# A change to a kernel

A Trainium2 kernel in raw Bass. Each change is traced through the code before it is run; then its result is given, and at the end why.

## The inputs

From the reference program:

~~~python
kernel_name = 'mk_xattn_ffn_d2_seqx_r4_fa2ed1'
~~~

The reference program's inputs, by name, type and shape:

~~~text
x: float32 [4, 1024, 256]
ctx_768: float32 [4, 77, 192]
mask_BxS2_bk0: bool [4, 77]
mask_BxS2_bf1: bool [4, 77]
L0_xattn_ln_x_g: float32 [192]
L0_xattn_ln_x_b: float32 [192]
L0_xattn_ln_l_g: float32 [256]
L0_xattn_ln_l_b: float32 [256]
L0_xattn_qn_g: float32 [64]
L0_xattn_kn_g: float32 [64]
L0_xattn_Wq: float32 [256, 256]
L0_xattn_Wkv: float32 [512, 192]
L0_xattn_Wlkv: float32 [512, 256]
L0_xattn_Wo: float32 [256, 256]
L0_xattn_bo: float32 [256]
L0_ffn_router_w: float32 [8, 256]
L0_ffn_w1: float32 [8, 1024, 256]
L0_ffn_b1: float32 [8, 1024]
L0_ffn_w2: float32 [8, 256, 1024]
L0_ffn_b2: float32 [8, 256]
L1_xattn_Wq: float32 [256, 256]
L1_xattn_Wk: float32 [192, 256]
L1_xattn_Wv: float32 [192, 256]
L1_xattn_Wo: float32 [256, 256]
L1_ffn_gate_w: float32 [256, 8]
L1_ffn_w1: float32 [8, 256, 512]
L1_ffn_w2: float32 [8, 256, 512]
L1_ffn_w3: float32 [8, 512, 256]
~~~

## The kernel

This version passes the check below. Parts that the changes do not touch are left out, as marked.

~~~python
from contextlib import ExitStack
import concourse.bass as bass
from concourse import mybir
F32 = mybir.dt.float32
F16 = mybir.dt.float16
I32 = mybir.dt.int32
U32 = mybir.dt.uint32
U8 = mybir.dt.uint8
ALU = mybir.AluOpType
ACT = mybir.ActivationFunctionType
AX = mybir.AxisListType
P = 128
B = 4
S = 1024
T = B * S // P
TB = S // P
D = 256
DC = 192
M = 77
# ... lines 20 to 22 left out
MASKED = -1e30
# ... lines 24 to 27 left out
E = 8
# ... lines 29 to 32 left out
class Mem:
    def __init__(self, nc, stack):
        self.nc, self.stack, self.own = nc, stack, []
    def sb(self, name, shape, dt=F32):
        return self.stack.enter_context(self.nc.sbuf_tensor(name, shape, dt))
    def ps(self, name, shape, dt=F32):
        return self.stack.enter_context(self.nc.psum_tensor(name, shape, dt))
    def sem(self, name):
        handle = self.nc.alloc_semaphore(name=name)
        self.own.append(handle)
        return handle
# ... lines 44 to 49 left out
def setup(nc, mem, g):
    g.x = mem.sb("x_sb", [P, T, D])
    g.ident = mem.sb("ident", [P, P])
    g.ident16 = mem.sb("ident16", [P, P], F16)
    g.ones = mem.sb("ones", [P, P])
    g.neghalf = mem.sb("neghalf", [P, 64])
    g.ctxT = mem.sb("ctxT", [P, 2, B, MP])
    g.stats = mem.sb("stats", [P, T, 6])
    g.mean = mem.sb("mean", [P, T])
    g.rstd = mem.sb("rstd", [P, T])
    g.gain = mem.sb("gain", [P, HD0])
    g.shift = mem.sb("shift", [P, B + 1])
    g.expert = mem.sb("expert", [1, NT], I32)
    g.slot_token = mem.sb("slot_token", [P, NT * C], U32)
    g.slot_weight = mem.sb("slot_weight", [P, NT * C])
    g.cleared = mem.sem("cleared")
    g.marked = mem.sem("marked")
# ... lines 67 to 81 stand in the diff
        ve = m.sb("ve_c", [M, B])
        rstd = m.sb("rstd_c", [M, B])
# ... lines 84 to 99 left out
        v_step, p_step = m.sem("c_v_step"), m.sem("c_p_step")
        t_done, ev, kv_done, sq_done = m.sem("c_t_done"), m.sem("c_ev"), m.sem("c_kv"), m.sem("c_sq")
        x_step, ld_next = m.sem("c_x"), m.sem("ld_next")
        hi_done, kt_done, kt_ev = m.sem("c_hi"), m.sem("c_ktd"), m.sem("c_ktev")
# ... lines 104 to 153 left out
        def _(pool):
            pool.memset(g.blank[:], 0.0).then_inc(g.marked, 1)
            pool.memset(g.ident[:], 0.0).then_inc(p_step, 1)
            pool.memset(g.ident16[:], 0.0).then_inc(p_step, 1)
            pool.memset(g.ones[:], 1.0).then_inc(g.consts, 1)
            pool.memset(g.neghalf[:], -0.5).then_inc(g.consts, 1)
            pool.wait_ge(p_step, 2)
# ... lines 161 to 163 left out
            pool.wait_ge(g.consts, 4)
            pool.wait_ge(v_step, 9)
# ... lines 166 to 173 stand in the diff
        def _(dve):
            def token_rows(t0, t1):
                if t0 == 0:
                    dve.wait_ge(g.x_in, 16 * B)
                for t in range(t0, t1):
                    dve.bn_stats(g.stats[:, t, :], g.x[:, t, :]).then_inc(x_step, 1)
            dve.wait_ge(ld_ctx, 16)
            for b in range(B):
                dve.bn_stats(stats[:, b, :], ctx[:, b, :]).then_inc(v_step, 1)
            dve.wait_ge(v_step, 4)
            for b in range(B):
                dve.bn_aggr(mv[:, b, :], stats[:, b, :]).then_inc(v_step, 1)
            dve.wait_ge(v_step, 8)
            dve.tensor_scalar(ve[:], mv[:, :, 1], LN_EPS, None, ALU.add).then_inc(v_step, 1)
            dve.wait_ge(p_step, 3)
            for b in range(B):
                dve.tensor_scalar(zc[:, b, :], ctx[:, b, :], mv[:, b, 0:1], rstd[:, b:b + 1],
                                  ALU.subtract, ALU.mult).then_inc(v_step, 1)
            token_rows(0, T // 2)
            dve.wait_ge(sq_done, 1)
            dve.tensor_reduce(ss[:], sq[:].rearrange("p b (h d) -> p (b h) d", d=HD0), AX.X,
                              ALU.add).then_inc(v_step, 1)
            dve.wait_ge(v_step, 14)
# ... lines 197 to 203 stand in the diff
                              kv[:, :, 0:D].rearrange("p b (h d) -> p b h d", d=HD0),
                              rn[:].rearrange("p (b h o) -> p b h o", b=B, o=1).to_broadcast([M, B, H0, HD0]),
                              ALU.mult).then_inc(v_step, 1)
            dve.wait_ge(ld_g, 16 * 7)
            dve.scalar_tensor_tensor(g.gain[:], gq[:], SCALE0, gk[:], ALU.mult, ALU.mult).then_inc(v_step, 1)
            dve.wait_ge(v_step, 17)
            dve.tensor_reduce(gabs[:], g.gain[:], AX.X, ALU.max, apply_absolute_value=True).then_inc(v_step, 1)
            dve.wait_ge(v_step, 18)
            dve.tensor_scalar(g.shift[:, B:B + 1], gabs[:], -float(HD0), None, ALU.mult).then_inc(v_step, 1)
            dve.tensor_scalar(g.shift[0:M, 0:B], mask[:], 1.0, -MASKED, ALU.subtract, ALU.mult).then_inc(v_step, 1)
            dve.wait_ge(v_step, 20)
            dve.tensor_scalar(g.shift[0:M, 0:B], g.shift[0:M, 0:B], g.shift[0:M, B:B + 1], None,
                              ALU.add).then_inc(v_step, 1)
            dve.wait_ge(hi_done, 1)
# ... lines 218 to 220 left out
        def _(pe):
# ... lines 222 to 238 left out
            pe.wait_ge(hi_done, 1)
            pe.wait_ge(v_step, 22)
            t16 = tr[:].bitcast(F16)
            for n in range(2):
                for h in range(B * H0):
# ... lines 244 to 265 stand in the diff
    STEPS = UNITS * KT
    EACH = TB * B // E
    with ExitStack() as st:
# ... lines 269 to 287 left out
        lo = m.ps("lower_banks", [P, 4, 512])
        mid = m.ps("middle_banks", [P, 2, 512])
        hi = m.ps("upper_banks", [P, 2, 512])
# ... lines 291 to 297 left out
        py = hi[:, 1, :].rearrange("p (c d) -> p c d", c=2)
        def y_bank(i):
            return py if i < 3 else pden.rearrange("p (c d) -> p c d", c=2)
        z_done, t1_done, e1_done, mm_done = m.sem("l_z"), m.sem("l_t1"), m.sem("l_e1"), m.sem("l_mm")
        sq_done, v_ev, ss_done, rn_done, qk_done = m.sem("l_sq"), m.sem("l_v"), m.sem("l_ss"), m.sem("l_rn"), m.sem("l_qk")
        hi_done, lo_done, t3_done, e3_act, e3_dve = m.sem("l_hi"), m.sem("l_lo"), m.sem("l_t3"), m.sem("l_e3a"), m.sem("l_e3v")
# ... lines 304 to 306 left out
        o_done, y_done, x_done, st_done = m.sem("a_o"), m.sem("a_y"), m.sem("a_x"), m.sem("a_st")
# ... lines 308 to 312 left out
        def _(sp):
            sp.wait_ge(g.marked, 1)
            for spare, done in zip(g.spare, w_kept):
# ... lines 316 to 321 stand in the diff
                sp.dma_start(raw[:, j % 2:j % 2 + 1, :].rearrange("p o (k n) -> p (o k) n", k=fetched.shape[1]), fetched
                             ).then_inc(w_ld[j % 2], 16)
# ... lines 324 to 327 left out
            def x_rows(b):
                sp.wait_ge(x_done, UNITS * (b + 1))
                sp.dma_start(g.rows[0][b * S:(b + 1) * S, :].rearrange("(t p) d -> p t d", p=P),
                             g.x[:, b * TB:(b + 1) * TB, :]).then_inc(g.x_home, 16)
            fetch(0)
            fetch(1)
            for j in range(TB * B):
                keep(j)
                if j + 2 < TB * B:
                    fetch(j + 2)
# ... lines 338 to 344 stand in the diff
            return P if k < TB else M
        LAG = 4
        def pipeline(stages):
            for s in range(-1, TB + LAG):
# ... lines 349 to 534 left out
        def sum_up(dve, b, n):
# ... lines 536 to 543 left out
            else:
                dve.wait_ge(acc_done, TB * (UNITS * b + u) + k - 1)
                r = rows(k)
                dve.tensor_tensor(acc[0:r, u % 2], acc[0:r, u % 2], pr[0:r, n % 4], ALU.add).then_inc(acc_done, 1)
        @block.gpsimd
        def _(pool):
            def root(t, i):
                pool.wait_ge(ss_done, 2 * t + 2)
                pool.tensor_tensor(rn[:, i, :], ss[:, i, :], g.neghalf[:, 0:2 * H0], ALU.pow).then_inc(rn_done, 1)
                pool.wait_ge(z_done, t + 1)
                xt = g.x[:, bass.ds(t, 1), :].rearrange("p o d -> p (o d)")
                pool.tensor_tensor(xt, xt, bo[:], ALU.add).then_inc(bo_done, 1)
            with pool.Fori(0, B) as b:
                pool.wait_ge(mm_done, b * TB + 1)
                pool.tensor_copy(cshift[:], g.shift[0:M, bass.ds(b, 1)]).then_inc(vc_done, 1)
                pool.tensor_copy(v[0:M, TB, :], g.vctx[:, bass.ds(b, 1), :].rearrange("p o d -> p (o d)")).then_inc(vc_done, 1)
# ... lines 560 to 565 stand in the diff
                t, i = first + l, l % 2
                if l >= 2:
                    dve.wait_ge(t1_done, t - 1)
                dve.tensor_scalar(z[:, i:i + 1, :], g.x[:, bass.ds(t, 1), :], g.mean[:, bass.ds(t, 1)],
                                  g.rstd[:, bass.ds(t, 1)], ALU.subtract, ALU.mult).then_inc(z_done, 1)
            def sums(first, l):
                t, i = first + l, l % 2
                dve.wait_ge(sq_done, t + 1)
                dve.tensor_reduce(ss[:, i, :], sq[:, i, :].rearrange("p (h d) -> p h d", d=HD0), AX.X,
                                  ALU.add).then_inc(ss_done, 1)
                dve.wait_ge(ss_done, 2 * t + 1)
                dve.tensor_scalar(ss[:, i, :], ss[:, i, :], 1.0 / HD0, RMS_EPS ** 2, ALU.mult, ALU.max).then_inc(ss_done, 1)
# ... lines 578 to 603 left out
            def residual(b, half):
                dve.wait_ge(bo_done, TB * b + TB)
                for r in range(2):
# ... lines 607 to 609 left out
                    dve.tensor_tensor(xt, xt, y_bank(i), ALU.add).then_inc(x_done, 1)
                    dve.wait_ge(x_done, UNITS * b + i + 1)
                    for c in range(2):
                        t = bass.ds(b * TB + 2 * i + c, 1)
                        dve.bn_stats(g.stats[:, t, :], g.x[:, t, :]).then_inc(st_done, 1)
            def weight_low(b, q):
                dve.wait_ge(w_hi, TB * b + q + 1)
                dve.scalar_tensor_tensor(split[:, q % 2, 1, :], raw[:, q % 2, :], WS, split[:, q % 2, 0, :],
                                         ALU.mult, ALU.subtract).then_inc(w_lo, 1)
            def body(b, more):
                first = b * TB
# ... lines 621 to 626 stand in the diff
                    if u > 0 and k == 2:
# ... lines 628 to 632 left out
                if more:
# ... lines 634 to 640 left out
            dve.wait_ge(st_done, T)
# ... lines 642 to 644 left out
C = 2
NT = (2 * B * S + E * (C * P - 1)) // (C * P)
SLOTS = NT * C * P
# ... lines 648 to 653 stand in the diff
    first = 0
    for home in g.homes:
# ... lines 656 to 662 stand in the diff
    SETS = COLS // WAYS
# ... lines 664 to 678 stand in the diff
        ecol = m.sb(nm("ecol"), [P, NT])
        lanes = m.sb(nm("lanes"), [P, P])
        blocks = m.sb(nm("blocks"), [P, NT * C])
# ... lines 682 to 706 stand in the diff
        def _(sp):
            def store(b):
# ... lines 709 to 715 stand in the diff
                if 1 + b < AHEAD:
                    bring_home(sp, g, layer, 1 + b)
            sp.wait_ge(stored, 16 * B)
# ... lines 719 to 728 stand in the diff
                    (rev[:], [[-1, E]], E, 0), (tiles[:], [[1, NT], [0, E]], 0, 0), (lanes[:], [[1, P]], 0, 0),
                    (blocks[:], [[P, NT * C]], 0, 0), (spare[:], [[0, NT], [P, C]], B * S, 1),
                    (ids[:], [[0, 2], [P, T]], -B * S, 1)):
                pool.iota(out, pattern=pattern, base=start, channel_multiplier=by_row,
# ... lines 733 to 739 stand in the diff
                    pe.wait_ge(ev, t - 1)
                for k in range(2):
                    last = pe.transpose(pz[t % 2][:, k, :], z[:, t % R, k * P:(k + 1) * P], g.ident[:])
                last.then_inc(t_done, 1)
            def logits(t):
                pe.wait_ge(ev, t + 1)
                for k in range(2):
                    last = pe.matmul(plg[:, t * E:(t + 1) * E], zTs[:, t % 2, k, :], gw[:, k, :],
                                     start=(k == 0), stop=(k == 1))
                last.then_inc(lg_done, 1)
            turn(0)
            for t in range(1, T):
# ... lines 752 to 762 stand in the diff
                    pe.wait_ge(lane_dve if n % 2 else lane_act, n // 2 + 1)
                    pe.wait_ge(block_done, 2 * n + 2)
                pe.matmul(pinv[:, 0:2 * NT * C], lane_hot[n % 2][:, w, :], block_hot[n % 2][:, w].rearrange("p h n -> p (h n)"),
                          start=(c == 0), stop=(c == COLS - 1)).then_inc(inv_done, 1)
        @block.scalar
        def _(act):
            def copy_out(t):
                act.wait_ge(t_done, t + 1)
                if t >= 2:
                    act.wait_ge(lg_done, t - 1)
                act.copy(zTs[:, t % 2], pz[t % 2][:, 0:2, :]).then_inc(ev, 1)
            def token_high(t):
# ... lines 775 to 788 stand in the diff
                for w in range(WAYS):
                    c = n * WAYS + w
                    last = act.activation(apart[:, w, :], lanes[:], ACT.Abs,
                                          bias=lane[:].rearrange("p k t -> p (k t)")[:, c:c + 1])
                last.then_inc(apart_done, 1)
                act.wait_ge(apart_done, n // 2 + 1)
# ... lines 795 to 802 stand in the diff
        def _(dve):
            def center(t):
                if t >= R:
                    dve.wait_ge(t_done, t - R + 1)
                dve.tensor_scalar(z[:, t % R, :], g.x[:, t, :], g.mean[:, t:t + 1], g.rstd[:, t:t + 1],
                                  ALU.subtract, ALU.mult).then_inc(z_done, 1)
            def token_low(t):
# ... lines 810 to 886 stand in the diff
            def per_lane(x, width):
                return x[:].rearrange("p (o n) -> p o n", o=1).to_broadcast([P, WAYS, width])
            def same_block(n):
                if n >= 2:
                    dve.wait_ge(inv_done, WAYS * (n - 1))
                dve.tensor_tensor(block_hot[n % 2][:, :, 0, :], per_lane(blocks, NT * C), per_column(block_of, n, NT * C),
                                  ALU.is_equal).then_inc(same_done, 1)
                if n % 2:
                    dve.tensor_tensor(lane_hot[1][:], per_lane(lanes, P), per_column(place, n, P), ALU.is_equal
# ... lines 896 to 909 stand in the diff
            step(dve.tensor_copy(g.expert[:], ecol[0:1, :]))
# ... lines 911 to 919 stand in the diff
    NU = 8
# ... lines 921 to 924 left out
    SPLIT = 1 + KINDS * E // 2
    with ExitStack() as st:
        m = Mem(nc, st)
        nm = g.name
        zt = m.sb(nm("zt"), [P, 2, C, 2 * D], F16)
        zTs = m.sb(nm("zTt"), [P, 2, 4, C * P], F16)
        h32 = m.sb(nm("h32"), [P, 2, 2, C * P])
        gt = m.sb(nm("g32"), [P, 2, 2, C * P]) if layer else None
# ... lines 933 to 940 left out
        py = [m.ps(nm(f"pyt{i}"), [P, 2, D]) for i in range(C)]
        ld = [m.sem(nm(f"zld{i}")) for i in range(2)]
# ... lines 943 to 953 left out
        hi_done, lo_done, dn_done, yev = m.sem(nm("hid")), m.sem(nm("lod")), m.sem(nm("dn")), m.sem(nm("yev"))
# ... lines 955 to 1073 left out
        def steps(eng, body):
# ... lines 1075 to 1091 left out
        def _(act):
            if layer == 0:
                act.wait_ge(w_kept[0], 16)
            def body(i, s, early):
# ... lines 1096 to 1111 left out
                def high(q):
# ... lines 1113 to 1118 left out
                    src = gt if layer else h32
# ... lines 1120 to 1127 left out
        def _(dve):
# ... lines 1129 to 1133 left out
            def hidden(i, s, early):
# ... lines 1135 to 1146 left out
                src = gt if layer else h32
# ... lines 1148 to 1151 left out
            def result(i, s, half, early):
# ... lines 1153 to 1158 left out
                for c in range(C):
                    share = g.slot_weight[:, bass.ds(C * i + c, 1)]
# ... lines 1161 to 1200 left out
def attention1_context(nc, g, a, at):
    with ExitStack() as st:
        m = Mem(nc, st)
        wk = m.sb("wk1", [P, 2, D])
# ... lines 1205 to 1213 left out
        ld, pool_done, mm_done, v_step, v_ev = m.sem("k_ld"), m.sem("k_pool"), m.sem("k_mm"), m.sem("k_v"), m.sem("k_vev")
# ... lines 1215 to 1256 left out
        def _(dve):
# ... lines 1258 to 1262 left out
            for hg in range(2):
                dve.scalar_tensor_tensor(kT[:, hg].rearrange("p b m -> p (b m)"), pk[:, hg, 0:B * M], SCALE1,
                                         mask[:].rearrange("p b m -> p (b m)"), ALU.mult, ALU.mult).then_inc(v_step, 1)
            dve.wait_ge(v_step, 4)
            dve.wait_ge(pool_done, 3)
            dve.tensor_reduce(odd[:], own[:].rearrange("p (r o) -> p o r", o=2), AX.X, ALU.add).then_inc(v_step, 1)
            dve.wait_ge(v_step, 5)
            for b in range(B):
                for hg in range(2):
                    dve.tensor_tensor(at.k[:, b, hg], kT[:, hg, b:b + 1, :].to_broadcast([P, 2, M]),
                                      odd[:].rearrange("p (o n) -> p o n", n=1).to_broadcast([P, 2, M]),
                                      ALU.mult).then_inc(kbd_done, 1)
            dve.wait_ge(kbd_done, 2 * B)
def attention1(nc, g, at):
    R = 4
# ... lines 1278 to 1283 stand in the diff
        zT = m.sb("zT1", [P, 2, P])
        qT = m.sb("qT1", [P, 2, P])
        s = m.sb("s1", [P, SLOT, H1, M])
        mx = m.sb("mx1", [P, SLOT, H1])
        sm = m.sb("sm1", [P, SLOT, H1])
# ... lines 1289 to 1293 left out
        stats = m.sb("stats1", [P, R, 6])
        mv = m.sb("mv1", [P, R, 2])
        ve = m.sb("ve1", [P, R])
        rstd = m.sb("rstd1", [P, R])
# ... lines 1298 to 1301 left out
        z_done, t_done, zT_ev, q_done, q_ev = (m.sem("b_" + n) for n in ("z", "t", "zTev", "q", "qev"))
        s_done, add_done, max_done, sub_done, e_done = (m.sem("b_" + n) for n in ("s", "add", "max", "sub", "e"))
        sum_done, r_done, n_done = (m.sem("b_" + n) for n in ("sum", "r", "n"))
        pt_done, pt_ev, v_done, o_done, o_ev, y_done, x_done, st_done = (
            m.sem("b_" + n) for n in ("pt", "ptev", "v", "o", "oev", "y", "x", "st"))
        seen, agg_done, ve_done, root_done = (m.sem("b_" + n) for n in ("seen", "agg", "ve", "root"))
        k_done = m.sem("b_k")
        ld = [m.sem(f"b_ld{i}") for i in range(2)]
        recycle(nc, g, m)
        block = st.enter_context(nc.Block())
        def steps(eng, body):
# ... lines 1313 to 1318 left out
            for c in range(head, 2 * TB + LAG + 2):
                body((B - 2) * TB, B - 2, c, lambda x: x < 2 * TB)
        @block.sync
        def _(sp):
            src = g.rows[0][0:B * S, :].rearrange("(t p) d -> p t d", p=P)
            for r in range(2):
                sp.dma_start(g.x[:, r:r + 1, :], src[:, r:r + 1, :]).then_inc(ld[r], 16)
            with sp.Fori(1, T // 2) as n:
                for r in range(2):
                    sp.wait_ge(ld[r], 16 * n)
                    sp.dma_start(g.x[:, bass.ds(2 * n + r, 1), :], src[:, bass.ds(2 * n + r, 1), :]).then_inc(ld[r], 16)
            for r in range(2):
                sp.wait_ge(ld[r], 16 * (T // 2))
            for b in range(B):
                sp.wait_ge(x_done, TB * (b + 1))
                sp.dma_start(g.rows[1][b * S:(b + 1) * S, :].rearrange("(t p) d -> p t d", p=P),
                             g.x[:, b * TB:(b + 1) * TB, :]).then_inc(g.x_home, 16)
        @block.tensor
        def _(pe):
            def body(base, b0, c, live):
                if live(c):
# ... lines 1340 to 1342 left out
                    pe.wait_ge(z_done, t + 1)
# ... lines 1344 to 1346 left out
                d = c - LAG
# ... lines 1348 to 1399 left out
        def _(act):
            def body(base, b0, c, live):
# ... lines 1402 to 1426 left out
                if live(c - 2):
                    i, t = (c - 2) % SLOT, base + c - 2
                    act.wait_ge(sub_done, t + 1)
                    act.activation(s[:, i], s[:, i], ACT.Exp).then_inc(e_done, 1)
            steps(act, body)
        def per_key(x):
            return x.rearrange("p (h o) -> p h o", o=1).to_broadcast([P, H1, M])
# ... lines 1434 to 1439 stand in the diff
                    pool.tensor_tensor(rstd[:, i:i + 1], ve[:, i:i + 1], g.neghalf[:, 0:1], ALU.pow).then_inc(root_done, 1)
                d = c - LAG
                if live(c - 3):
                    i = (c - 3) % SLOT
                    pool.wait_ge(r_done, base + c - 2)
                    pool.tensor_tensor(s[:, i], s[:, i], per_key(rs[:, i, :]), ALU.mult).then_inc(n_done, 1)
                if live(c - 1):
                    i = (c - 1) % SLOT
                    pool.wait_ge(max_done, base + c)
                    pool.tensor_tensor(s[:, i], s[:, i], per_key(mx[:, i, :]), ALU.subtract).then_inc(sub_done, 1)
            steps(pool, body)
        @block.vector
        def _(dve):
            def center(base, c):
# ... lines 1454 to 1456 left out
                i = c % R
                dve.wait_ge(root_done, t + 1)
                dve.tensor_scalar(z[:, c % 2:c % 2 + 1, :], g.x[:, bass.ds(t, 1), :], mv[:, i, 0:1],
                                  rstd[:, i:i + 1], ALU.subtract, ALU.mult).then_inc(z_done, 1)
            def variance(base, c):
                i = c % R
                dve.bn_aggr(mv[:, i, :], stats[:, i, :]).then_inc(agg_done, 1)
            def with_eps(base, c):
                t, i = base + c, c % R
                dve.wait_ge(agg_done, t + 1)
                dve.tensor_scalar(ve[:, i:i + 1], mv[:, i, 1:2], LN_EPS, None, ALU.add).then_inc(ve_done, 1)
            def tile_stats(base, b0, c):
                t = base + c
                dve.wait_ge(ld[c % 2], 16 * (TB // 2) * b0 + 16 * (c // 2) + 16)
# ... lines 1471 to 1476 stand in the diff
                        dve.wait_ge(pt_done, 4 * (t - SLOT) + 4)
                    dve.wait_ge(s_done, t + 1)
                    dve.tensor_tensor(s[:, i].rearrange("p (n j) m -> p n j m", n=C),
                                      psc[:, :, 0:4 * M].rearrange("p n (j m) -> p n j m", m=M),
                                      at.bias[:, bass.ds(b0 + (c - 1) // TB, 1), :].rearrange("p (n o) m -> p n o m", n=1)
                                      .to_broadcast([P, C, 4, M]), ALU.add).then_inc(add_done, 1)
                d = c - LAG - 1
                if live(d):
# ... lines 1485 to 1487 left out
                    dve.tensor_tensor(xt, xt, back[:, 0:D].rearrange("p (o d) -> p o d", o=1), ALU.add).then_inc(x_done, 1)
# ... lines 1489 to 1536 left out
def program(nc, a, out):
# ... lines 1538 to 1542 left out
    g.rows = [nc.dram_tensor("token_rows", [B * S + SPARE, D], F32, kind="Internal").ap(), out]
# ... lines 1544 to 1551 left out
    with ExitStack() as whole:
        mem = Mem(nc, whole)
        setup(nc, mem, g)
        with ExitStack() as st:
# ... lines 1556 to 1560 left out
            g.gl = m.sb("gl", [P, 2])
            g.bl = m.sb("bl", [P, 2])
# ... lines 1563 to 1576 stand in the diff
        with ExitStack() as st:
            m = Mem(nc, st)
# ... lines 1579 to 1585 left out
            attention1(nc, g, at)
        g.phase = "e1_"
# ... lines 1588 to 1594 stand in the diff
def kernel(**inputs):
# ... lines 1596 to 1604 left out
~~~

## The check

Each version is built for the chip and then run in the instruction-level simulator with its race detector on. The run must end, and the outputs must be finite and agree with the reference within bounds. A version can fail by a data race, a semaphore race, a deadlock, NaN or inf, wrong values, a read of memory that it has not written, or a refusal by the build. The simulator fills memory that was never written with NaN and refuses most reads of bytes that still belong to an earlier tile.

## Change 1, to the kernel above

~~~diff
--- before.py
+++ after.py
@@ -67,15 +67,15 @@
     g.x_in = mem.sem("x_in")
     g.consts = mem.sem("consts")
     g.stat_steps, g.stat_roots = mem.sem("stat_steps"), mem.sem("stat_roots")
-    g.stat_seen, g.stat_runs = 0, 1
+    g.stat_tmp = mem.sb("stat_tmp", [P, 4, T])
+    g.stat_ve = mem.sb("stat_ve", [P, T])
+    g.gw = mem.sb("gate_rows", [P, 2, 2, E])
     g.x_home = mem.sem("x_home")
     g.w_home = [mem.sem(f"w_home{i}") for i in range(2)]
 def attention0_inputs(nc, g, a):
     with ExitStack() as st:
         m = Mem(nc, st)
         ctx = m.sb("ctx", [M, B, DC])
-        tmp = m.sb("tok_tmp", [P, 4, T])
-        tok_ve = m.sb("tok_ve", [P, T])
         zc = m.sb("zc", [M, B, DC])
         stats = m.sb("stats_c", [M, B, 6])
         mv = m.sb("mv_c", [M, B, 2])
@@ -166,8 +166,7 @@
             pool.tensor_tensor(rstd[:], ve[:], g.neghalf[0:M, 0:B], ALU.pow).then_inc(p_step, 1)
             pool.wait_ge(v_step, 15)
             pool.tensor_tensor(rn[:], ss[:], g.neghalf[0:M, 0:B * H0], ALU.pow).then_inc(p_step, 1)
-            pool.wait_ge(g.stat_steps, 7)
-            pool.tensor_tensor(g.rstd[:], tok_ve[:], g.neghalf[:, 0:T], ALU.pow).then_inc(g.stat_roots, 1)
+            roots(pool, g, 1, 0, T)
             pool.wait_ge(g.stat_roots, 1)
             pool.wait_ge(p_step, 4)
         @block.vector
@@ -197,7 +196,7 @@
             dve.tensor_scalar(ss[:], ss[:], 1.0 / HD0, RMS_EPS ** 2, ALU.mult, ALU.max).then_inc(v_step, 1)
             token_rows(T // 2, T)
             dve.wait_ge(x_step, T)
-            summarise(dve, g, tmp, tok_ve, True)
+            summarise(dve, g, 1, 0, T, True)
             dve.wait_ge(p_step, 4)
             dve.wait_ge(sq_done, 2)
             dve.tensor_tensor(kn[:].rearrange("p (b h) d -> p b h d", b=B),
@@ -244,22 +243,25 @@
                     last = pe.transpose(t16[:, 2 * n + h // 8, (h % 8) * MP:(h % 8) * MP + M],
                                         khl[:, h, n:n + 2, :].rearrange("p o d -> p (o d)"), g.ident16[0:M, 0:M])
             last.then_inc(kt_done, 1)
-def summarise(dve, g, tmp, ve, twice):
-    seen = g.stat_seen
-    g.stat_seen += 7
-    stats, steps = g.stats, g.stat_steps
+def summarise(dve, g, run, t0, t1, twice):
+    seen = 7 * (run - 1)
+    tmp, ve = g.stat_tmp[:, :, t0:t1], g.stat_ve[:, t0:t1]
+    stats, steps = g.stats[:, t0:t1, :], g.stat_steps
     dve.tensor_tensor(tmp[:, 0, :], stats[:, :, 1], stats[:, :, 4], ALU.add).then_inc(steps, 1)
     dve.tensor_tensor(tmp[:, 1, :], stats[:, :, 1], stats[:, :, 4], ALU.subtract).then_inc(steps, 1)
     dve.tensor_tensor(tmp[:, 2, :], stats[:, :, 2], stats[:, :, 5], ALU.add).then_inc(steps, 1)
     dve.wait_ge(steps, seen + 3)
-    dve.tensor_scalar(g.mean[:], tmp[:, 0, :], 0.5, None, ALU.mult).then_inc(steps, 1)
+    dve.tensor_scalar(g.mean[:, t0:t1], tmp[:, 0, :], 0.5, None, ALU.mult).then_inc(steps, 1)
     dve.tensor_tensor(tmp[:, 3, :], tmp[:, 1, :], tmp[:, 1, :], ALU.mult).then_inc(steps, 1)
     dve.wait_ge(steps, seen + 5)
     dve.scalar_tensor_tensor(tmp[:, 0, :], tmp[:, 3, :], D / 4, tmp[:, 2, :], ALU.mult, ALU.add).then_inc(steps, 1)
     dve.wait_ge(steps, seen + 6)
     grow, eps = (1.0 + LN_EPS, LN_EPS ** 2) if twice else (1.0, LN_EPS)
-    dve.tensor_scalar(ve[:], tmp[:, 0, :], grow / D, eps, ALU.mult, ALU.add).then_inc(steps, 1)
-def attention0(nc, g):
+    dve.tensor_scalar(ve, tmp[:, 0, :], grow / D, eps, ALU.mult, ALU.add).then_inc(steps, 1)
+def roots(pool, g, run, t0, t1):
+    pool.wait_ge(g.stat_steps, 7 * run)
+    pool.tensor_tensor(g.rstd[:, t0:t1], g.stat_ve[:, t0:t1], g.neghalf[:, t0:t1], ALU.pow).then_inc(g.stat_roots, 1)
+def attention0(nc, g, a):
     HALF = S // 2
     KT = TB + 1
     UNITS = 4
@@ -316,6 +318,8 @@
                 sp.dma_start(spare.rearrange("(c p) d -> p c d", p=P), g.blank[:]).then_inc(done, 16)
             sp.dma_start(g.zrows[B * S:B * S + SPARE, :].rearrange("(c p) d -> p c d", p=P), g.blank[:].bitcast(F16)
                          ).then_inc(g.cleared, 16)
+            for i, gate in enumerate((a["routerT"], a["gate"])):
+                sp.dma_start(g.gw[:, i], gate.rearrange("(k p) e -> p k e", p=P)).then_inc(g.cleared, 16)
             def fetch(j):
                 src, first = g.pieces[0][j % EACH]
                 fetched = src(j // EACH)
@@ -338,7 +342,7 @@
                 if j >= TB and j % TB == 1:
                     x_rows(j // TB - 1)
             x_rows(B - 1)
-            sp.wait_ge(g.cleared, 16)
+            sp.wait_ge(g.cleared, 48)
             for i in range(2):
                 sp.wait_ge(w_kept[i], 16 * (TB * B // 2 + 1))
         def rows(k):
@@ -560,6 +564,7 @@
                 with pool.Fori(0, TB // 2) as n:
                     for i in range(2):
                         root(b * TB + 2 * n + i, i)
+            roots(pool, g, 2, 0, LAST)
         @block.vector
         def _(dve):
             def center(first, l):
@@ -621,6 +626,9 @@
                 pipeline([(lambda l: center(first, l), -1, 2), (lambda l: low(first, l), 3, 0),
                           (lambda l: norm(first, l), 2, 0), (lambda l: sums(first, l), 1, 0),
                           (lambda l: queries_out(first, l), 4, 0), (lambda l: l % 2 and weight_low(b, l // 2), 4, 0)])
+                if not more:
+                    dve.wait_ge(st_done, LAST)
+                    summarise(dve, g, 2, 0, LAST, False)
                 for n in range(STEPS):
                     u, k = divmod(n, KT)
                     sum_up(dve, b, n)
@@ -648,6 +656,8 @@
 PIECE = 1024
 SPARE = C * P
 AHEAD = 5
+AFTER = 2
+LAST = (B - 1) * TB
 def bring_home(eng, g, layer, e):
     if e > 0:
         eng.wait_ge(g.w_home[layer], 32 * e)
@@ -656,7 +666,7 @@
         n = home.shape[3]
         eng.dma_start(home[:, :, e, :], g.parts[layer][:, :, e, first:first + n]).then_inc(g.w_home[layer], 16)
         first += n
-def route(nc, g, layer, gate):
+def route(nc, g, layer):
     R = 4
     COLS = 2 * T
     WAYS = 8
@@ -664,15 +674,13 @@
     with ExitStack() as st:
         m = Mem(nc, st)
         nm = g.name
-        stat_tmp = m.sb(nm("stat_tmp"), [P, 4, T])
-        stat_ve = m.sb(nm("stat_ve"), [P, T])
         z = m.sb(nm("z"), [P, R, D])
         parts = g.x[:].bitcast(F16)
         lane_hot = [m.sb(nm(f"lane_hot{i}"), [P, WAYS, P]) for i in range(2)]
         block_hot = [m.sb(nm(f"block_hot{i}"), [P, WAYS, 2, NT * C]) for i in range(2)]
         apart = m.sb(nm("apart"), [P, WAYS, P])
         zTs = m.sb(nm("zTs"), [P, 2, 2, P])
-        gw = m.sb(nm("gw"), [P, 2, E])
+        gw = g.gw[:, layer]
         upper = m.sb(nm("upper"), [P, P])
         rev = m.sb(nm("rev"), [P, E])
         tiles = m.sb(nm("tiles"), [P, NT, E])
@@ -682,25 +690,26 @@
         spare = m.sb(nm("spare"), [P, NT * C])
         ids = m.sb(nm("ids"), [P, 2, T])
         lg, l2, oh0 = (m.sb(nm(f"r{i}"), [P, T, E]) for i in range(3))
-        oh1, wk, wk2, ex = (z[:, i, :].rearrange("p (t e) -> p t e", e=E) for i in range(4))
+        oh1, wk, wk2, ex = (lane_hot[0][:, 2 * i:2 * i + 2, :].rearrange("p w (t e) -> p (w t) e", e=E) for i in range(4))
         m0, m1, r0, e1, sm, den = (m.sb(nm(f"c{i}"), [P, T]) for i in range(6))
         slot, lane, place, block_of, low8, token, share = (m.sb(nm(f"s{i}"), [P, 2, T]) for i in range(7))
         sloti, lanei, low8i = (m.sb(nm(f"si{i}"), [P, 2, T], I32) for i in range(3))
         cnt, cumt, base = (m.sb(nm(f"e{i}"), [P, E]) for i in range(3))
+        passed = m.sb(nm("passed"), [P, T + 1, E])
         cnti, cntj = (m.sb(nm(f"ei{i}"), [P, E], I32) for i in range(2))
         pz = [m.ps(nm(f"pz{i}"), [P, 4, P]) for i in range(2)]
         plg = m.ps(nm("plg"), [P, 512])
         prk = m.ps(nm("prk"), [P, 512])
         ptot = m.ps(nm("ptot"), [P, 512])
         pinv = m.ps(nm("pinv"), [P, 512])
-        ld, z_done, hi_done, lo_done = m.sem(nm("ld")), m.sem(nm("z_")), m.sem(nm("hi")), m.sem(nm("lo"))
+        z_done, hi_done, lo_done = m.sem(nm("z_")), m.sem(nm("hi")), m.sem(nm("lo"))
+        chosen, shifted, lanes_known = (m.sem(nm(n)) for n in ("chosen", "shifted", "lanes_known"))
+        scanned = m.sem(nm("scanned"))
         t_done, ev, lg_done, p_step = m.sem(nm("t")), m.sem(nm("ev")), m.sem(nm("lg")), m.sem(nm("p"))
         v_step, ex_done, rk_done = m.sem(nm("v")), m.sem(nm("ex")), m.sem(nm("rk"))
         stored = m.sem(nm("stored"))
         apart_done, lane_act, lane_dve, same_done, block_done, inv_done = (
             m.sem(nm(n)) for n in ("apart", "lane_a", "lane_v", "same", "blk", "inv"))
-        summed, roots = g.stat_seen + 7, g.stat_runs
-        g.stat_runs += 2
         recycle(nc, g, m)
         block = st.enter_context(nc.Block())
         @block.sync
@@ -709,7 +718,6 @@
                 sp.wait_ge(lo_done, TB * (b + 1))
                 sp.dma_start(g.zrows[b * S:(b + 1) * S, :].rearrange("(t p) d -> p t d", p=P),
                              parts[:, b * TB:(b + 1) * TB, :]).then_inc(stored, 16)
-            sp.dma_start(gw[:], gate.rearrange("(k p) e -> p k e", p=P)).then_inc(ld, 16)
             bring_home(sp, g, layer, 0)
             for b in range(B):
                 store(b)
@@ -719,10 +727,8 @@
             sp.wait_ge(g.x_home, 16 * B * (layer + 1))
         @block.gpsimd
         def _(pool):
-            pool.wait_ge(g.stat_steps, summed)
-            for t0, t1 in ((0, 4), (4, T)):
-                pool.tensor_tensor(g.rstd[:, t0:t1], stat_ve[:, t0:t1], g.neghalf[:, t0:t1], ALU.pow
-                                   ).then_inc(g.stat_roots, 1)
+            roots(pool, g, 3 + 2 * layer, LAST, T)
+            pool.memset(passed[:, 0, :], 0.0).then_inc(p_step, 1)
             pool.affine_select(out=upper[:], in_=g.ones[:], compare_op=ALU.is_gt, fill=0.0, base=0,
                                pattern=[[1, P]], channel_multiplier=-1).then_inc(p_step, 1)
             for out, pattern, start, by_row in (
@@ -733,7 +739,6 @@
                           allow_small_or_imprecise_dtypes=True).then_inc(p_step, 1)
         @block.tensor
         def _(pe):
-            pe.wait_ge(ld, 16)
             def turn(t):
                 pe.wait_ge(z_done, t + 1)
                 if t >= 2:
@@ -752,11 +757,12 @@
                 turn(t)
                 logits(t - 1)
             logits(T - 1)
-            pe.wait_ge(p_step, 7)
-            pe.wait_ge(v_step, CHOSEN)
-            sel = z[:, 1, :]
-            pe.matmul(prk[:, 0:T * E], upper[:], sel, start=True, stop=True)
-            pe.matmul(ptot[:, 0:T * E], g.ones[:], sel, start=True, stop=True).then_inc(rk_done, 1)
+            pe.wait_ge(p_step, 8)
+            pe.wait_ge(chosen, B)
+            pe.matmul(prk[:, 0:T * E], upper[:], lane_hot[0][:, 2:4, :].rearrange("p w n -> p (w n)"), start=True, stop=False)
+            pe.wait_ge(scanned, E)
+            pe.matmul(prk[:, 0:T * E], g.ones[:], passed[:, 0:T, :].rearrange("p t e -> p (t e)"), start=False, stop=True)
+            pe.matmul(ptot[:, 0:E], g.ones[:], passed[:, T, :], start=True, stop=True).then_inc(rk_done, 1)
             for c in range(COLS):
                 n, w = divmod(c, WAYS)
                 if w == 0:
@@ -775,14 +781,19 @@
                 if t % TB == 0:
                     act.wait_ge(g.x_home, 16 * (B * layer + t // TB + 1))
                 act.copy(parts[:, t, 0:D], z[:, t % R, :]).then_inc(hi_done, 1)
+            def exponentials(b):
+                ts = slice(b * TB, (b + 1) * TB)
+                act.wait_ge(shifted, b + 1)
+                act.activation(ex[:, ts, :], l2[:, ts, :], ACT.Exp).then_inc(ex_done, 1)
+                act.activation(e1[:, ts], sm[:, ts], ACT.Exp).then_inc(ex_done, 1)
             for t in range(T):
                 copy_out(t)
                 token_high(t)
-            act.wait_ge(v_step, SHIFTED)
-            act.activation(ex, l2[:], ACT.Exp).then_inc(ex_done, 1)
-            act.activation(e1[:], sm[:], ACT.Exp).then_inc(ex_done, 1)
-            act.wait_ge(p_step, 7)
-            act.wait_ge(v_step, LANES)
+                if t >= TB and t % TB == AFTER + 2:
+                    exponentials(t // TB - 1)
+            exponentials(B - 1)
+            act.wait_ge(p_step, 8)
+            act.wait_ge(lanes_known, 1)
             for n in range(0, SETS, 2):
                 if n:
                     act.wait_ge(lane_act, n // 2)
@@ -795,8 +806,8 @@
                 if n:
                     act.wait_ge(inv_done, WAYS * (n - 1))
                 act.activation(lane_hot[0][:], apart[:], ACT.Relu, bias=g.ones[:, 0:1], scale=-1.0).then_inc(lane_act, 1)
-        def over_e(x):
-            return x.rearrange("p (t o) -> p t o", o=1).to_broadcast([P, T, E])
+        def over_e(x, n=T):
+            return x.rearrange("p (t o) -> p t o", o=1).to_broadcast([P, n, E])
         def over_t(x, n=T, p=P):
             return x.rearrange("p (o e) -> p o e", o=1).to_broadcast([p, n, E])
         @block.vector
@@ -810,77 +821,80 @@
                 dve.wait_ge(hi_done, t + 1)
                 dve.tensor_tensor(parts[:, t, D:2 * D], z[:, t % R, :], parts[:, t, 0:D], ALU.subtract
                                   ).then_inc(lo_done, 1)
-            summarise(dve, g, stat_tmp, stat_ve, False)
-            dve.wait_ge(g.stat_roots, roots + 1)
+            n = [0]
+            def step(ins):
+                n[0] += 1
+                ins.then_inc(v_step, 1)
+                dve.wait_ge(v_step, n[0])
+            def choose(b):
+                ts = slice(b * TB, (b + 1) * TB)
+                dve.wait_ge(lg_done, (b + 1) * TB)
+                step(dve.tensor_copy(lg[:, ts, :].rearrange("p t e -> p (t e)"), plg[:, b * TB * E:(b + 1) * TB * E]))
+                for src, top, oh in ((lg, m0, oh0), (l2, m1, oh1)):
+                    step(dve.tensor_reduce(top[:, ts], src[:, ts, :], AX.X, ALU.max))
+                    step(dve.tensor_tensor(wk[:, ts, :], src[:, ts, :], over_e(top[:, ts], TB), ALU.is_equal))
+                    step(dve.tensor_tensor(wk2[:, ts, :], wk[:, ts, :], over_t(rev[:], TB), ALU.mult))
+                    step(dve.tensor_reduce(r0[:, ts], wk2[:, ts, :], AX.X, ALU.max))
+                    step(dve.tensor_tensor(oh[:, ts, :], over_t(rev[:], TB), over_e(r0[:, ts], TB), ALU.is_equal))
+                    if src is lg:
+                        step(dve.scalar_tensor_tensor(l2[:, ts, :], oh0[:, ts, :], MASKED, lg[:, ts, :],
+                                                      ALU.mult, ALU.add))
+                dve.tensor_tensor(wk[:, ts, :], oh0[:, ts, :], oh1[:, ts, :], ALU.add).then_inc(chosen, 1)
+                if b == B - 1:
+                    dve.wait_ge(chosen, B)
+                    for e in range(E):
+                        dve.tensor_tensor_scan(passed[:, 1:T + 1, e], g.ones[:, 0:T], wk[:, :, e], 0.0,
+                                               ALU.mult, ALU.add).then_inc(scanned, 1)
+                step(dve.tensor_tensor(l2[:, ts, :], lg[:, ts, :], over_e(m0[:, ts], TB), ALU.subtract))
+                dve.tensor_tensor(sm[:, ts], m1[:, ts], m0[:, ts], ALU.subtract).then_inc(shifted, 1)
+            def weigh(b):
+                ts = slice(b * TB, (b + 1) * TB)
+                dve.wait_ge(ex_done, 2 * b + 2)
+                step(dve.tensor_reduce(den[:, ts], ex[:, ts, :], AX.X, ALU.add))
+                step(dve.tensor_scalar(den[:, ts], den[:, ts], 1e-9, 1.0, ALU.mult, ALU.add))
+                step(dve.tensor_tensor(den[:, ts], den[:, ts], e1[:, ts], ALU.add))
+                step(dve.reciprocal(share[:, 0, ts], den[:, ts]))
+                step(dve.tensor_tensor(share[:, 1, ts], share[:, 0, ts], e1[:, ts], ALU.mult))
+            dve.wait_ge(g.stat_roots, 2 + 2 * layer)
             for t in range(R):
-                if t == 1:
-                    dve.wait_ge(g.stat_roots, roots + 2)
                 center(t)
             for t in range(T):
                 token_low(t)
                 if t + R < T:
                     dve.wait_ge(lo_done, t + 1)
+                    if t + R == LAST:
+                        dve.wait_ge(g.stat_roots, 3 + 2 * layer)
                     center(t + R)
-            n = [0]
-            def step(ins):
-                n[0] += 1
-                ins.then_inc(v_step, 1)
-                dve.wait_ge(v_step, n[0])
-            dve.wait_ge(lg_done, T)
-            dve.wait_ge(lo_done, T)
-            dve.wait_ge(p_step, 7)
-            step(dve.tensor_copy(lg[:].rearrange("p t e -> p (t e)"), plg[:, 0:T * E]))
-            for src, top, oh in ((lg, m0, oh0), (l2, m1, oh1)):
-                step(dve.tensor_reduce(top[:], src[:], AX.X, ALU.max))
-                step(dve.tensor_tensor(wk, src[:], over_e(top[:]), ALU.is_equal))
-                step(dve.tensor_tensor(wk2, wk, over_t(rev[:]), ALU.mult))
-                step(dve.tensor_reduce(r0[:], wk2, AX.X, ALU.max))
-                step(dve.tensor_tensor(oh[:], over_t(rev[:]), over_e(r0[:]), ALU.is_equal))
-                if src is lg:
-                    step(dve.scalar_tensor_tensor(l2[:].rearrange("p t e -> p (t e)"), oh0[:].rearrange("p t e -> p (t e)"),
-                                                  MASKED, lg[:].rearrange("p t e -> p (t e)"), ALU.mult, ALU.add))
-            step(dve.tensor_tensor(wk, oh0[:], oh1, ALU.add))
-            assert n[0] == CHOSEN
-            step(dve.tensor_tensor(l2[:], lg[:], over_e(m0[:]), ALU.subtract))
-            step(dve.tensor_tensor(sm[:], m1[:], m0[:], ALU.subtract))
-            assert n[0] == SHIFTED, n[0]
+                if t == 1:
+                    summarise(dve, g, 3 + 2 * layer, LAST, T, False)
+                if t == 2:
+                    dve.wait_ge(p_step, 8)
+                if t >= TB and t % TB == AFTER:
+                    choose(t // TB - 1)
+                if t >= TB and t % TB == AFTER + 3:
+                    weigh(t // TB - 1)
+            choose(B - 1)
             dve.wait_ge(rk_done, 1)
-            dve.wait_ge(ex_done, 1)
-            step(dve.tensor_reduce(den[:], ex, AX.X, ALU.add))
-            tot = ptot[:, 0:T * E].rearrange("p (t e) -> p t e", e=E)
-            step(dve.tensor_copy(ex, tot))
-            step(dve.tensor_scalar(wk2, ex, 0.0, 1.0, ALU.mult, ALU.add))
-            for e in range(E):
-                last = dve.tensor_tensor_scan(l2[:, :, e], wk2[:, :, e], ex[:, :, e], 0.0, ALU.mult, ALU.add)
-                n[0] += 1
-                last.then_inc(v_step, 1)
-            dve.wait_ge(v_step, n[0])
-            step(dve.tensor_scalar(cnti[:], l2[:, T - 1, :], float(C * P - 1), None, ALU.add))
+            step(dve.tensor_scalar(cnti[:], ptot[:, 0:E], float(C * P - 1), None, ALU.add))
             step(dve.tensor_scalar(cntj[:], cnti[:], (C * P).bit_length() - 1, None, ALU.logical_shift_right))
             step(dve.tensor_copy(cnt[:], cntj[:]))
-            step(dve.tensor_tensor_scan(cumt[:], wk2[:, 0, :], cnt[:], 0.0, ALU.mult, ALU.add))
+            step(dve.tensor_tensor_scan(cumt[:], g.ones[:, 0:E], cnt[:], 0.0, ALU.mult, ALU.add))
             step(dve.tensor_tensor(base[:], cumt[:], cnt[:], ALU.subtract))
             step(dve.tensor_scalar(base[:], base[:], float(C * P), None, ALU.mult))
-            step(dve.tensor_tensor(l2[:], l2[:], ex, ALU.subtract))
-            step(dve.tensor_tensor(l2[:], l2[:], prk[:, 0:T * E].rearrange("p (t e) -> p t e", e=E), ALU.add))
-            step(dve.tensor_tensor(l2[:], l2[:], over_t(base[:]), ALU.add))
+            step(dve.tensor_tensor(l2[:], prk[:, 0:T * E].rearrange("p (t e) -> p t e", e=E), over_t(base[:]), ALU.add))
             for k, oh in enumerate((oh0, oh1)):
                 step(dve.tensor_tensor(wk2, oh[:], l2[:], ALU.mult))
                 step(dve.tensor_reduce(slot[:, k, :], wk2, AX.X, ALU.add))
             step(dve.tensor_copy(sloti[:], slot[:]))
             step(dve.tensor_scalar(lanei[:], sloti[:], P - 1, None, ALU.bitwise_and))
-            step(dve.tensor_scalar(lane[:], lanei[:], -1.0, None, ALU.mult))
-            assert n[0] == LANES, n[0]
+            dve.tensor_scalar(lane[:], lanei[:], -1.0, None, ALU.mult).then_inc(lanes_known, 1)
+            dve.wait_ge(lanes_known, 1)
             step(dve.tensor_tensor(block_of[:], slot[:], lane[:], ALU.add))
             step(dve.tensor_copy(place[:], lanei[:]))
             step(dve.tensor_scalar(low8i[:], sloti[:], C * P - 1, None, ALU.bitwise_and))
             step(dve.tensor_scalar(low8[:], low8i[:], -1.0, None, ALU.mult))
             step(dve.tensor_tensor(token[:], ids[:], low8[:], ALU.add))
-            dve.wait_ge(ex_done, 2)
-            step(dve.tensor_scalar(den[:], den[:], 1e-9, 1.0, ALU.mult, ALU.add))
-            step(dve.tensor_tensor(den[:], den[:], e1[:], ALU.add))
-            step(dve.reciprocal(share[:, 0, :], den[:]))
-            step(dve.tensor_tensor(share[:, 1, :], share[:, 0, :], e1[:], ALU.mult))
+            weigh(B - 1)
             def per_column(x, n, width):
                 return x[:].rearrange("p k t -> p (k t)")[:, n * WAYS:(n + 1) * WAYS].rearrange(
                     "p (w o) -> p w o", o=1).to_broadcast([P, WAYS, width])
@@ -896,14 +910,14 @@
                                       ).then_inc(lane_dve, 1)
             same_block(0)
             for i in range(SETS):
-                if i + 1 < SETS:
-                    same_block(i + 1)
                 hot = block_hot[i % 2]
                 dve.wait_ge(same_done, i + 1)
                 dve.tensor_tensor(hot[:, :, 1, :], hot[:, :, 0, :], per_column(share, i, NT * C), ALU.mult
                                   ).then_inc(block_done, 1)
                 dve.tensor_tensor(hot[:, :, 0, :], hot[:, :, 0, :], per_column(token, i, NT * C), ALU.mult
                                   ).then_inc(block_done, 1)
+                if i + 1 < SETS:
+                    same_block(i + 1)
             step(dve.tensor_tensor(tiles[:], tiles[:], over_t(cumt[:], NT), ALU.is_ge))
             step(dve.tensor_reduce(ecol[:], tiles[:], AX.X, ALU.add))
             step(dve.tensor_scalar(ecol[:], ecol[:], float(E - 1), None, ALU.min))
@@ -911,9 +925,6 @@
             dve.wait_ge(inv_done, COLS)
             step(dve.tensor_tensor(g.slot_token[:], pinv[:, 0:NT * C], spare[:], ALU.add))
             step(dve.tensor_copy(g.slot_weight[:], pinv[:, NT * C:2 * NT * C]))
-CHOSEN = 13
-SHIFTED = 15
-LANES = 42
 def experts(nc, g, a, layer):
     F = F0 if layer == 0 else F1
     NF = F // P
@@ -1278,6 +1289,7 @@
     LAG = 4
     SLOT = 4
     C = 4
+    SUMMARY = TB + LAG + 3
     with ExitStack() as st:
         m = Mem(nc, st)
         z = m.sb("z1", [P, 2, D])
@@ -1434,6 +1446,8 @@
         @block.gpsimd
         def _(pool):
             def body(base, b0, c, live):
+                if c == SUMMARY:
+                    roots(pool, g, 4, 0, LAST)
                 if live(c + 1):
                     i = (c + 1) % R
                     pool.wait_ge(ve_done, base + c + 2)
@@ -1471,6 +1485,9 @@
                 dve.wait_ge(g.consts, 4)
                 dve.bn_stats(stats[:, c % R, :], g.x[:, bass.ds(t, 1), :]).then_inc(seen, 1)
             def body(base, b0, c, live):
+                if c == SUMMARY:
+                    dve.wait_ge(st_done, LAST)
+                    summarise(dve, g, 4, 0, LAST, False)
                 if live(c - 1):
                     i, t = (c - 1) % SLOT, base + c - 1
                     if c - 1 >= SLOT:
@@ -1563,14 +1580,14 @@
             g.bo = m.sb("bo_row", [P, D])
             g.wo = m.sb("wo0", [P, 2, D])
             attention0_inputs(nc, g, a)
-            attention0(nc, g)
+            attention0(nc, g, a)
         wA = mem.sb("weights_a", [P, 2, E, 2 * F0], F16)
         def block_of(w, part, e, offset, n):
             return w[:, part, bass.ds(e, 1), offset:offset + n].rearrange("p o n -> p (o n)")
         with ExitStack() as st:
             wB = Mem(nc, st).sb("weights_b", [P, 2, E, (F0 // P) * D], F16)
             g.homes = [wA, wB]
-            route(nc, g, 0, a["routerT"])
+            route(nc, g, 0)
             g.up_w = lambda part, e, k, f: block_of(wA, part, e, k * F0 + f * P, P)
             g.down_w = lambda part, e, f: block_of(wB, part, e, f * D, D)
             experts(nc, g, a, 0)
@@ -1588,7 +1605,7 @@
         with ExitStack() as st:
             w3 = Mem(nc, st).sb("weights_3", [P, 2, E, (F1 // P) * D], F16)
             g.homes = [wA, w3]
-            route(nc, g, 1, a["gate"])
+            route(nc, g, 1)
             g.up_w = lambda part, e, k, f: block_of(wA, part, e, f // 4 * PIECE + k * F1 + f % 4 * P, P)
             g.down_w = lambda part, e, f: block_of(w3, part, e, f * D, D)
             experts(nc, g, a, 1)
~~~

### Trace

1. The hunks, in diff order.
- `setup`: adds `g.stat_tmp`, `g.stat_ve`, `g.gw`; drops the running counters.
- `attention0_inputs`: `summarise` run 1 and `roots` replace the local buffers.
- `summarise` and `roots`: take run and tile range.
- `attention0`: loads `g.gw` on `g.cleared`, raising the wait to 48; run 2 covers tiles 0..23.
- `route` setup: `gw` comes from `g.gw`; `oh1, wk, wk2, ex` move from `z` to `lane_hot[0]`; adds `passed` and semaphores `chosen, shifted, lanes_known, scanned`; drops `ld`.
- `route` pool: `roots` and one memset, with `p_step` up to 8.
- `route` PE: `prk` is summed from two matmuls.
- `route` ACT: exponentials per batch; the lane loop waits on `lanes_known`.
- `route` DVE: `choose`/`weigh` per batch inside the tile loop; `weigh(B - 1)` late; `same_block` moved.
- `attention1`: run 4 at `SUMMARY`. `program`: call signatures.

2. Statistics counts. Runs are 1, 2, 3, 4, 5, each adding 7 to `stat_steps` and 1 to `stat_roots`. Layer 0 waits for 2 before `center(0)` and for 3 at `t + R == LAST`, t = 20. Layer 1 waits for 4 and 5. Run 3 is issued at t = 1, well before t = 20, and writes `stat_ve[:, 24:32]`, while the root of run 2 reads `0:24`. The columns are disjoint, and the numbers agree.

3. Does run 2 or 4 wait for ever? `SUMMARY` = 8 + 4 + 3 = 15; the tail has base 16, so residual additions have reached d = c - 5 = 9, tile 25, by the previous trip. `st_done` 24 is plausible there, but the increments in attention 1 are in left-out lines. In attention 0 the placing of the last residual before `if not more` is also left out. Nothing printed shows a hang.

4. `g.gw`: two loads of 16 plus the blank store of 16 give 48, which SP awaits before the block ends. The tile is [P, 2, 2, E], and `g.gw[:, layer]` is [P, 2, E] for `gw[:, k, :]`. PE reads it in a later block. Written before read.

5. `p_step`: one memset, one select, six iotas make 8. Every wait reads 8. `passed[:, 0, :]` is memset, and rows 1..32 are scanned for all 8 experts; PE waits for `scanned` 8 before reading. The scan operands have 32 elements each.

6. Shape of the aliases: `lane_hot[0][:, 2 * i:2 * i + 2, :]` is 2 × 128 = 256 elements, equal to T·E = 32·8. `oh1` takes ways 0-1, `wk` 2-3, `wk2` 4-5, `ex` 6-7. The `(w t)` merge has step 8 throughout. The shapes hold.

7. Progress of the interleaved loop. `choose(0)` comes after `token_low(10)` and waits for `lg_done` 8. `logits(7)` follows `turn(8)`, which needs `z_done` 9; `center(8)` is issued at t = 4. ACT runs `exponentials(0)` at t = 12 and waits for `shifted` 1, given by `choose(0)`, which needs only `hi_done` 11. `weigh(0)` comes after `token_low(13)`, needing `hi_done` 14, after the exponentials. No cycle.

8. Is `plg` safe to read in `choose(0)`? DVE reads `plg[:, 0:64]` after `dve.wait_ge(lg_done, 8)`. PE keeps going: `logits(8)` writes `plg[:, 64:72]`, waiting only for `ev` 9; `center` has by t = 10 been issued through tile 14. `plg` is [P, 512] fp32, exactly one 2 KiB bank. The Trainium skill's PSUM page states that a TensorE write and a VectorE access to the same bank and quadrant collide even at disjoint columns, and that guarding must be by bank. No PE wait depends on the DVE's copy of `plg`. The old code read once after `lg_done` T, when no logits matmul remained. For b = 0, 1, 2 the read is unordered against tiles 8, 16, 24 and onward. In time: ACT's `copy_out` for those tiles may already have been done, or may fall within the copy; the schedule decides whether both engines meet.

9. The life of `lane_hot[0]` next. After `dve.tensor_scalar(lane[:], ...).then_inc(lanes_known, 1)` DVE issues five stepped operations, then `weigh(B - 1)`, whose first instruction after the `ex_done` 8 wait reads `ex[:, 24:32, :]`. By the layout in step 6 that is way 7, columns 64..127, of `lane_hot[0]`.

ACT, released by `act.wait_ge(p_step, 8)` and `act.wait_ge(lanes_known, 1)`, takes n = 0: eight `Abs` activations into `apart`, a wait for `apart_done` 1, no `inv_done` wait since n is 0, then `act.activation(lane_hot[0][:], ...)` over all eight ways. That write covers the `ex` bytes.

10. Does anything order the write after the `den` reduce? The ACT waits between are `p_step`, `lanes_known` and `apart_done`. `lanes_known` is incremented before `weigh(B - 1)`; `ex_done` orders only ACT's earlier write before the read. Neither `v_step` nor `block_done` is awaited by ACT there. All lines of this stretch are printed. In the former code `ex` lay in `z`, and the `den` reduction preceded `LANES`. The read and write are unordered on every schedule, in both layers. If ACT wins, the share denominators would also be wrong.

11. The other aliases: `wk` is read by PE in the `prk` matmul, and DVE waits for `rk_done` before `lanes_known`, so that one is ordered. `wk2` and `oh1` are last read in the slot reductions, before `lanes_known`. Only `ex` outlives the signal.

12. Remaining places. With `same_block(i + 1)` moved, `same_block(2)` at i = 1 waits for `inv_done` 8, which needs `block_done` 2 and `lane_act` 1, both already given. `prk` uses start on the first matmul and accumulates in the second within its own bank. `ptot[:, 0:E]` is 8 wide, and `cnti` reads 8. These close.

13. Weighing. Two unordered pairs are found: the `plg` bank shared by PE writes and the DVE copy, met first in time in `route` for layer 0, and the `ex` bytes under ACT's `lane_hot[0]` write, which lacks any ordering edge. Both belong to the same class, and a race detector should stop on one before the outputs are compared.

Verdict before the run: it fails with a data race (chance of passing: 4 in 100).

### Result

The version failed with a data race.

~~~text
PsumBankConflict: PSUM bank conflict (core 0): DVE READ(e0_plg) and the earlier PE WRITE(e0_plg) both use PSUM bank 2, partitions 0-31, and nothing orders them: the earlier instruction is PE instruction #1638 and engine DVE is only synchronized with PE instructions through #1632.
Prior Instruction I-3503 :  PE Matmult out=[dt.float32@e0_plg_set+80:[[512, 128], [1, 8]]] in=[dt.float32@gate_rows_set+8:[[32, 128], [1, 8]], dt.float32@e0_zTs_set+128:[[512, 128], [1, 128]]] start_tensor_calc=False stop_tensor_calc=True tile_size=(128, 128) tile_position=(0, 0)  update:S[e0_lg]++1
Current Instruction I-3999 : DVE TensorCopy wait:S[e0_lg]>=8 out=[dt.float32@e0_r0_set:[[256, 128], [1, 64]]] in=[dt.float32@e0_plg_set:[[512, 128], [1, 64]]]  update:S[e0_v]++1
~~~

## Trying a fix

Step 8 found it: `e0_plg` column 80 is tile 10's PE #1638, while `choose(0)` waited `e0_lg` 8, covering #1632. Step 10's `ex` race remains; unmentioned, `l2[:]` is overwritten before ACT's last exponential is awaited. Alternate `plg` banks; weigh earlier, curing both.

~~~diff
--- before.py
+++ after.py
@@ -699,5 +699,5 @@
         cnti, cntj = (m.sb(nm(f"ei{i}"), [P, E], I32) for i in range(2))
         pz = [m.ps(nm(f"pz{i}"), [P, 4, P]) for i in range(2)]
-        plg = m.ps(nm("plg"), [P, 512])
+        plg = [m.ps(nm(f"plg{i}"), [P, 512]) for i in range(2)]
         prk = m.ps(nm("prk"), [P, 512])
         ptot = m.ps(nm("ptot"), [P, 512])
@@ -750,5 +750,5 @@
                 pe.wait_ge(ev, t + 1)
                 for k in range(2):
-                    last = pe.matmul(plg[:, t * E:(t + 1) * E], zTs[:, t % 2, k, :], gw[:, k, :],
+                    last = pe.matmul(plg[t // TB % 2][:, t * E:(t + 1) * E], zTs[:, t % 2, k, :], gw[:, k, :],
                                      start=(k == 0), stop=(k == 1))
                 last.then_inc(lg_done, 1)
@@ -830,5 +830,5 @@
                 ts = slice(b * TB, (b + 1) * TB)
                 dve.wait_ge(lg_done, (b + 1) * TB)
-                step(dve.tensor_copy(lg[:, ts, :].rearrange("p t e -> p (t e)"), plg[:, b * TB * E:(b + 1) * TB * E]))
+                step(dve.tensor_copy(lg[:, ts, :].rearrange("p t e -> p (t e)"), plg[b % 2][:, b * TB * E:(b + 1) * TB * E]))
                 for src, top, oh in ((lg, m0, oh0), (l2, m1, oh1)):
                     step(dve.tensor_reduce(top[:, ts], src[:, ts, :], AX.X, ALU.max))
@@ -882,4 +882,5 @@
             step(dve.tensor_tensor(base[:], cumt[:], cnt[:], ALU.subtract))
             step(dve.tensor_scalar(base[:], base[:], float(C * P), None, ALU.mult))
+            weigh(B - 1)
             step(dve.tensor_tensor(l2[:], prk[:, 0:T * E].rearrange("p (t e) -> p t e", e=E), over_t(base[:]), ALU.add))
             for k, oh in enumerate((oh0, oh1)):
@@ -895,5 +896,4 @@
             step(dve.tensor_scalar(low8[:], low8i[:], -1.0, None, ALU.mult))
             step(dve.tensor_tensor(token[:], ids[:], low8[:], ALU.add))
-            weigh(B - 1)
             def per_column(x, n, width):
                 return x[:].rearrange("p k t -> p (k t)")[:, n * WAYS:(n + 1) * WAYS].rearrange(
~~~

At `choose(b)` only logits of the next batch can be in flight, now in the other bank. A bank is reused two batches later: `turn(16)` waits for `center(16)`, which DVE issues after `choose(0)`. Seven of eight PSUM banks are used. The earlier `weigh(B - 1)` awaits `ex_done` 8 before `l2` is overwritten and `lanes_known` given; ACT needs only `shifted` 4, so no cycle arises. The left-out loop around `SUMMARY` in `attention1` is the main remaining risk. Chance of passing: 80 in 100.

The patched version failed with a semaphore race.

~~~text
SemaphoreRace: Activation (I-12642) waits for semaphore $106 x_home >= 80, which can be met by SP (I-9174) (incremented it to 80) and also by SP (I-9180) (incremented it to 128): on hardware the wait may pass after either.
~~~

### A second try, on top of the first

The bank conflict of the first try is gone; a later fault that it hid now shows. In layer 1, `token_high(0)` waits for 16 * (4 + 0 + 1) = 80 on `x_home`. SP in `attention1` adds 16 for each of four row stores, giving 80, 96, 112 and 128, with no wait for one store's completion before the next. The message names I-9174 for 80 and I-9180 for 128: the last store's increment is ordered neither after the wait nor after the counted ones. The deleted `gw` load, queued on SP behind these stores and awaited by PE through `ld`, was likely what ordered them before ACT. A repair must count every store of the layer before `parts` overwrites `g.x`: 64, then 128.

~~~diff
--- before.py
+++ after.py
@@ -779,6 +779,6 @@
                 act.copy(zTs[:, t % 2], pz[t % 2][:, 0:2, :]).then_inc(ev, 1)
             def token_high(t):
-                if t % TB == 0:
-                    act.wait_ge(g.x_home, 16 * (B * layer + t // TB + 1))
+                if t == 0:
+                    act.wait_ge(g.x_home, 16 * B * (layer + 1))
                 act.copy(parts[:, t, 0:D], z[:, t % R, :]).then_inc(hi_done, 1)
             def exponentials(b):
~~~

At 64 and 128 the wait counts all four stores of its layer, so no increment of that layer stays uncounted. Layer 1's stores come in a later block, after layer 0's wait. SP already waits for the same totals at the end of `route`, and the stores were issued in the block before, so no deadlock follows. What remains is an ordering that the removed `ld` wait may have given elsewhere, and the numbers at the end, not yet compared. Chance of passing: 80 in 100.

The patched version passed the check.

The passing run covers four patched hazards together, in the simulator and not on a chip: those on `plg` and `x_home`, which the messages reported, and those on `ex` and `l2`, which no message named. The last patch over-orders: all tiles now await four stores, layer 0 included, where no run reported a race. "`e0_lg` 8, covering #1632" is false: 8 reaches #1626; `center(14)`'s `t_done` 11 gives #1632. "A repair must count every store" is false: waits between stores also serve. The `ld` explanation stayed untested.

## Why change 1 failed

The deciding rule is that of the Trainium skill's PSUM page: guard by bank and quadrant, not by address. There, a PE write overlapping a VectorE read raises `PSUM_COLLISION` even at disjoint columns, and the colliding read mostly gets wrong data. A chip run in which they overlap is therefore harmed. Before the change, the single copy came after `lg_done` T, when no logits matmul remained.

The second fault falls under the counting rule: an increment that a wait did not count is safe if ordered after the wait or after the counted increments. In layer 1 the last row store of `attention1`, which takes `x_home` to 128, had neither order against the wait for 80.

The trace in hindsight. Step 8 decided the first fault, by the true cause. Its "No PE wait depends on the DVE's copy" is false: `center(15)` follows `choose(0)`, so `turn(15)` and `logits(14)` are held behind it. "unordered against tiles 8, 16, 24 and onward" is also false: tile 8 is ordered before the copy, and the open tiles are 9-12, 17-20 and 25-28.

Step 7's "needs only `hi_done` 11" omits `p_step` 8.

The `ex` race of steps 9 and 10 holds in the code, though no run reported it. Step 13's "Two unordered pairs" is too few. The trace missed DVE overwriting `l2` after `rk_done` while ACT's last `Exp` of `l2` may still read it; in the patched version the earlier `weigh(B - 1)` orders both. It also missed ACT's unchanged wait on `x_home` in layer 1. Step 3 rested on left-out lines; the passing run shows that runs 2 and 4 do not hang.

To carry over. When one late PSUM read is split into reads inside the producer's loop, check by bank and quadrant which later PE writes each copy can meet, counting both the waits before it and those behind it. When a wait on another engine moves later or is dropped, recheck every buffer that engine still reads or overwrites, and every partial count on a semaphore that several DMAs share.
